# Completion signalling for the ring of broadcast C rows in the Mamba phase

A Trainium2 kernel in raw Bass, reviewed for correctness before it was run.

## The reference

~~~python
import numpy as np
import jax
import jax.numpy as jnp
def _softmax(x, axis=-1):
    return jax.nn.softmax(x, axis=axis)
def _gelu(x):
    return jax.nn.gelu(x, approximate=True)
def _silu(x):
    return jax.nn.silu(x)
def _sigmoid(x):
    return jax.nn.sigmoid(x)
def _layernorm(x, axis=-1, eps=1e-05):
    m = jnp.mean(x, axis=axis, keepdims=True)
    v = jnp.var(x, axis=axis, keepdims=True)
    return (x - m) / jnp.sqrt(v + eps)
def _scatter_add(tgt, idx, src, axis=0):
    return tgt.at[idx].add(src)
def _segment_sum(src, seg, n):
    return jax.ops.segment_sum(src, seg, n)
kernel_name = 'mk_seq_postln_d1_jaxref_r4_8a79c0'
def setup_inputs(seed: int=0):
    np.random.seed(seed)
    _w = jnp.asarray
    def _L0_attn_setup():
        import jax, jax.numpy as jnp
        import numpy as np
        from functools import partial
        B_, L_, H_, DIN_, K_, N_, R_ = (2, 512, 256, 512, 4, 16, 64)
        def _selective_scan(x, delta, A, Bm, Cm, D):
            dA = jnp.exp(jnp.einsum('bld,dn->bldn', delta, A))
            dBx = jnp.einsum('bld,bln->bldn', delta * x, Bm)
            b, l, d, n = dA.shape
            def step(z, inp):
                dA_t, dBx_t, c_t = inp
                z = dA_t * z + dBx_t
                y = jnp.einsum('bdn,bn->bd', z, c_t)
                return (z, y)
            z0 = jnp.zeros((b, d, n), x.dtype)
            _, ys = jax.lax.scan(step, z0, (jnp.moveaxis(dA, 1, 0), jnp.moveaxis(dBx, 1, 0), jnp.moveaxis(Cm, 1, 0)))
            y = jnp.moveaxis(ys, 0, 1)
            return y + x * D
        key = jax.random.key(seed)
        ks = jax.random.split(key, 9)
        s = lambda f: 1.0 / f ** 0.5
        A = jnp.tile(jnp.arange(1, N_ + 1, dtype=jnp.float32)[None, :], (DIN_, 1))
        return {'hidden_states': jax.random.normal(ks[0], (B_, L_, H_), jnp.float32), 'w_in': jax.random.normal(ks[1], (2 * DIN_, H_), jnp.float32) * s(H_), 'w_conv': jax.random.normal(ks[2], (DIN_, 1, K_), jnp.float32) * s(DIN_), 'w_xproj': jax.random.normal(ks[3], (R_ + 2 * N_, DIN_), jnp.float32) * s(DIN_), 'w_dt': jax.random.normal(ks[4], (DIN_, R_), jnp.float32) * s(R_), 'b_dt': jnp.zeros((DIN_,), jnp.float32), 'A_log': jnp.log(A), 'D': jnp.ones((DIN_,), jnp.float32), 'w_out': jax.random.normal(ks[5], (H_, DIN_), jnp.float32) * s(DIN_)}
    _L0_attn_in = _L0_attn_setup()
    def _L0_ffn_setup():
        import jax, jax.numpy as jnp
        import numpy as np
        NUM_HEADS = 16
        TOP_K = 2
        key = jax.random.key(seed)
        ks = jax.random.split(key, 5)
        B, S, D, E = (4, 512, 256, 8)
        scale = 0.02
        return {'x': jax.random.normal(ks[0], (B, S, D), dtype=jnp.float32), 'W_qkv': jax.random.normal(ks[1], (D, 3 * D), dtype=jnp.float32) * scale, 'b_qkv': jnp.zeros((3 * D,), dtype=jnp.float32), 'W_gate': jax.random.normal(ks[2], (D, E), dtype=jnp.float32) * scale, 'b_gate': jnp.zeros((E,), dtype=jnp.float32), 'W_experts': jax.random.normal(ks[3], (E, D, D), dtype=jnp.float32) * scale, 'b_experts': jnp.zeros((E, D), dtype=jnp.float32)}
    _L0_ffn_in = _L0_ffn_setup()
    _d = {'L0_attn_hidden_states': _L0_attn_in['hidden_states'], 'L0_attn_w_in': _L0_attn_in['w_in'], 'L0_attn_w_conv': _L0_attn_in['w_conv'], 'L0_attn_w_xproj': _L0_attn_in['w_xproj'], 'L0_attn_w_dt': _L0_attn_in['w_dt'], 'L0_attn_b_dt': _L0_attn_in['b_dt'], 'L0_attn_A_log': _L0_attn_in['A_log'], 'L0_attn_D': _L0_attn_in['D'], 'L0_attn_w_out': _L0_attn_in['w_out'], 'L0_ffn_W_qkv': _L0_ffn_in['W_qkv'], 'L0_ffn_b_qkv': _L0_ffn_in['b_qkv'], 'L0_ffn_W_gate': _L0_ffn_in['W_gate'], 'L0_ffn_b_gate': _L0_ffn_in['b_gate'], 'L0_ffn_W_experts': _L0_ffn_in['W_experts'], 'L0_ffn_b_experts': _L0_ffn_in['b_experts']}
    _x0 = _d['L0_attn_hidden_states']
    _d['L0_attn_hidden_states'] = jax.random.normal(jax.random.fold_in(jax.random.key(seed), 1), (8, 1024, 256), dtype=_x0.dtype)
    del _x0
    return _d
def reference(L0_attn_hidden_states, L0_attn_w_in, L0_attn_w_conv, L0_attn_w_xproj, L0_attn_w_dt, L0_attn_b_dt, L0_attn_A_log, L0_attn_D, L0_attn_w_out, L0_ffn_W_qkv, L0_ffn_b_qkv, L0_ffn_W_gate, L0_ffn_b_gate, L0_ffn_W_experts, L0_ffn_b_experts):
    def _L0_attn_ref(hidden_states, w_in, w_conv, w_xproj, w_dt, b_dt, A_log, D, w_out):
        import jax, jax.numpy as jnp
        import numpy as np
        from functools import partial
        B_, L_, H_, DIN_, K_, N_, R_ = (2, 512, 256, 512, 4, 16, 64)
        def _selective_scan(x, delta, A, Bm, Cm, D):
            dA = jnp.exp(jnp.einsum('bld,dn->bldn', delta, A))
            dBx = jnp.einsum('bld,bln->bldn', delta * x, Bm)
            b, l, d, n = dA.shape
            def step(z, inp):
                dA_t, dBx_t, c_t = inp
                z = dA_t * z + dBx_t
                y = jnp.einsum('bdn,bn->bd', z, c_t)
                return (z, y)
            z0 = jnp.zeros((b, d, n), x.dtype)
            _, ys = jax.lax.scan(step, z0, (jnp.moveaxis(dA, 1, 0), jnp.moveaxis(dBx, 1, 0), jnp.moveaxis(Cm, 1, 0)))
            y = jnp.moveaxis(ys, 0, 1)
            return y + x * D
        b, l, h = hidden_states.shape
        d_in, n = A_log.shape
        hs_res = hidden_states @ w_in.T
        hs, res = (hs_res[..., :d_in], hs_res[..., d_in:])
        xc = jnp.moveaxis(hs, 1, 2)
        xc = jax.lax.conv_general_dilated(xc, w_conv, window_strides=(1,), padding=[(K_ - 1, 0)], dimension_numbers=('NCH', 'OIH', 'NCH'), feature_group_count=d_in)
        hs = jax.nn.silu(jnp.moveaxis(xc, 1, 2))
        A = -jnp.exp(A_log)
        x_dbl = hs @ w_xproj.T
        dt, Bm, Cm = (x_dbl[..., :R_], x_dbl[..., R_:R_ + n], x_dbl[..., R_ + n:])
        delta = jax.nn.softplus(dt @ w_dt.T + b_dt)
        y = _selective_scan(hs, delta, A, Bm, Cm, D)
        y = y * jax.nn.silu(res)
        return y @ w_out.T
    def _L0_ffn_ref(x, W_qkv, b_qkv, W_gate, b_gate, W_experts, b_experts):
        import jax, jax.numpy as jnp
        import numpy as np
        NUM_HEADS = 16
        TOP_K = 2
        B, S, D = x.shape
        H = NUM_HEADS
        hd = D // H
        E = W_gate.shape[-1]
        qkv = (x @ W_qkv + b_qkv).reshape(B, S, 3, H, hd)
        q, k, v = (qkv[:, :, 0], qkv[:, :, 1], qkv[:, :, 2])
        attn = jnp.einsum('bqhd,bkhd->bhqk', q, k) / jnp.sqrt(jnp.asarray(hd, x.dtype))
        attn = jax.nn.softmax(attn, axis=-1)
        attn_out = jnp.einsum('bhqk,bkhd->bqhd', attn, v).reshape(B, S, D)
        gate = jax.nn.softmax(x @ W_gate + b_gate, axis=-1)
        top_g, top_i = jax.lax.top_k(gate, TOP_K)
        combine = jnp.sum(jax.nn.one_hot(top_i, E, dtype=x.dtype) * top_g[..., None], axis=2)
        expert_out = jnp.einsum('bsd,edf->bsef', x, W_experts) + b_experts
        moe_out = jnp.einsum('bsef,bse->bsf', expert_out, combine)
        return attn_out + moe_out
    x = L0_attn_hidden_states
    x = _layernorm(x + _L0_attn_ref(x, L0_attn_w_in, L0_attn_w_conv, L0_attn_w_xproj, L0_attn_w_dt, L0_attn_b_dt, L0_attn_A_log, L0_attn_D, L0_attn_w_out), axis=-1)
    x = _layernorm(x + _L0_ffn_ref(x, L0_ffn_W_qkv, L0_ffn_b_qkv, L0_ffn_W_gate, L0_ffn_b_gate, L0_ffn_W_experts, L0_ffn_b_experts), axis=-1)
    return x
_drawn_inputs = setup_inputs
def setup_inputs(seed=0):
    import zlib
    import numpy as np
    out = dict(_drawn_inputs(seed))
    spreads = {'L0_attn_b_dt': (0.0, 2.0),
     'L0_attn_D': (1.0, 0.6),
     'L0_ffn_b_qkv': (0.0, 0.1),
     'L0_ffn_b_gate': (0.0, 0.1),
     'L0_ffn_b_experts': (0.0, 0.329)}
    factors = {'L0_attn_w_xproj': 8.0,
     'L0_attn_w_dt': 8.0,
     'L0_attn_A_log': 28.819,
     'L0_ffn_W_qkv': 5.679}
    for name, (base, spread) in spreads.items():
        noise = np.random.default_rng([zlib.crc32(name.encode()), seed]).standard_normal(out[name].shape)
        drawn = base * np.exp(spread * noise) if base else spread * noise
        out[name] = jnp.asarray(drawn.astype(out[name].dtype))
    for name, factor in factors.items():
        out[name] = (out[name] * factor).astype(out[name].dtype)
    return out
~~~

## The kernel before

This version failed with a semaphore race:

~~~text
SemaphoreRace: Pool (I-667) waits for semaphore $134 c_row_loaded >= 16, which can be met by SP (I-73) (incremented it to 16) and also by SP (I-81) (incremented it to 64): on hardware the wait may pass after either.
~~~

Parts that the change does not touch are left out, as marked.

~~~python
from contextlib import ExitStack
import concourse.bass as bass
from concourse import mybir
F32 = mybir.dt.float32
BF16 = mybir.dt.bfloat16
F32R = mybir.dt.float32r
ALU = mybir.AluOpType
ACT = mybir.ActivationFunctionType
AX = mybir.AxisListType
P = 128
NB = 8
T = 1024
TT = T // P
H = 256
KH = H // P
DIN = 512
M = DIN // P
NS = 16
R = 64
KC = 4
PAD = KC - 1
HALF = 512
HEADS = 16
HD = H // HEADS
E = 8
QR = 6 * HD
QPART = (0, 0, 1, 1, 0, 2)
KPART = (0, 1, 0, 1, 2, 0)
QM = QR + 3
CRING = 4
VC = 32
EPS = 1e-5
def ds(start, n):
    return bass.ds(start, n)
def layer_norm_stats(dve, stats, ln, chain, value):
    mean_e, mean_o, dev_e, dev_o = (stats[:, :, i] for i in (1, 4, 2, 5))
    dve.tensor_tensor(ln[:, 0, :], mean_e, mean_o, ALU.add).then_inc(chain, 1)
    dve.tensor_tensor(ln[:, 2, :], mean_e, mean_o, ALU.subtract).then_inc(chain, 1)
    dve.tensor_tensor(ln[:, 1, :], dev_e, dev_o, ALU.add).then_inc(chain, 1)
    dve.wait_ge(chain, value(3))
    dve.scalar_tensor_tensor(out=ln[:, 2, :], in0=ln[:, 2, :], scalar=0.25, in1=ln[:, 2, :],
                             op0=ALU.mult, op1=ALU.mult).then_inc(chain, 1)
    dve.tensor_scalar(ln[:, 0, :], ln[:, 0, :], -0.5, None, ALU.mult).then_inc(chain, 1)
    dve.wait_ge(chain, value(4))
    return dve.scalar_tensor_tensor(out=ln[:, 1, :], in0=ln[:, 1, :], scalar=1.0 / H, in1=ln[:, 2, :],
                                    op0=ALU.mult, op1=ALU.add)
def mamba_phase(nc, d):
    with ExitStack() as ctx:
        def sb(name, shape, dt=F32):
            return ctx.enter_context(nc.sbuf_tensor(name, shape, dt))
        def sem(name):
            return ctx.enter_context(nc.semaphore(name))
        ps = ctx.enter_context(nc.psum_tensor("ps1", [P, 8, HALF], F32))
        def pair(i):
            return ps[:, 2 * i:2 * i + 2, :].rearrange("p a b -> p (a b)")
        w_in = sb("w_in", [P, 2, KH, 2 * DIN], F32R)
        w_xp = sb("w_xp", [P, M, R + 2 * NS])
        w_dt = sb("w_dt", [R, DIN])
        w_out = sb("w_out", [P, M, H])
        w_conv = sb("w_conv", [P, M, KC])
        b_dt = sb("b_dt", [P, M])
        d_col = sb("d_col", [P, M])
        a_col = sb("a_col", [P, M, NS])
        ident = sb("ident1", [P, P])
        d_diag = sb("d_diag", [P, M, P])
        row_sel = sb("row_sel", [3 * 2 * NS, NS, P], BF16)
        one_col = sb("one_col1", [P, 1])
        xT = sb("xT", [P, 2, KH, T], F32R)
        x_nat = sb("x_nat", [P, TT, H])
        h_raw = sb("h_raw", [P, M, PAD + T])
        hs = sb("hs", [P, M, T])
        s_res = sb("s_res", [P, M, T])
        bc_parts = sb("bc_parts", [3 * 2 * NS, T], BF16)
        bc_mid = sb("bc_mid", [2 * NS, T], BF16)
        delta = sb("delta", [P, M, T])
        u = sb("u", [P, M, T])
        dt, bc_rest, bc_full = u[0:R, 0, :], u[0:2 * NS, 1, :], u[R:R + 2 * NS, 2, :]
        dA = sb("dA", [P, 2, T])
        raw_w = dA
        raw_x = [h_raw[:, k, PAD:PAD + T] for k in range(KH)]
        sp_t = sb("sp_t", [P, 2, T])
        z = sb("z", [P, 2, T])
        zC = sb("zC", [P, 2, T])
        c_rows = sb("c_rows", [P, CRING, T])
        sp_x = c_rows[:, CRING - 2:CRING, :]
        conv = (z[:, 0, :], z[:, 1, :], sp_t[:, 0, :], sp_t[:, 1, :])
        sp_e = (dA[:, 0, :], dA[:, 1, :], zC[:, 0, :], zC[:, 1, :])
        sp_l = (h_raw[:, 2, PAD:PAD + T], h_raw[:, 3, PAD:PAD + T], sp_x[:, 0, :], sp_x[:, 1, :])
        sp_d = (sp_t[:, 0, :], sp_t[:, 1, :], z[:, 0, :], z[:, 1, :])
        yg = sb("yg", [P, M, T])
        stats = sb("stats1", [P, TT, 6])
        ln = sb("ln1", [P, 3, TT])
        eps_col = sb("eps_col1", [P, 1])
        rstd = sb("rstd1", [P, TT])
        s_wi = sem("w_in_loaded")
        s_w = sem("weights_loaded1")
        s_const = sem("constants_ready1")
        s_a = sem("a_exp_done")
        s_wh = sem("w_in_high_part")
        s_ws = sem("w_in_split")
        s_xt = sem("xT_loaded")
        s_xh = sem("xT_high_part")
        s_xl = sem("xT_low_part")
        s_xn = sem("x_loaded")
        s_in = sem("in_proj_done")
        s_ev = sem("in_proj_taken")
        s_cv = sem("conv_step")
        s_cvd = sem("conv_done")
        s_cvp = sem("conv_step_pool")
        s_cvpd = sem("conv_done_pool")
        s_hs = sem("hs_done")
        s_xp = sem("x_proj_done")
        s_dt = sem("dt_taken")
        s_bcs = sem("bc_split_step")
        s_bc = sem("bc_parts_done")
        s_dtp = sem("dt_proj_done")
        s_abs = sem("abs_done")
        s_relu = sem("relu_done")
        s_exp = sem("exp_done")
        s_ln = sem("log_done")
        s_spc = sem("softplus_step")
        s_dl = sem("delta_done")
        s_spp = sem("softplus_step_pool")
        s_dlp = sem("delta_done_pool")
        s_u = sem("u_done")
        s_b = sem("b_rows_ready")
        s_cf = sem("c_full_ready")
        s_cw = sem("c_written")
        s_cl = sem("c_row_loaded")
        s_da = sem("dA_ready")
        s_dbx = sem("dBx_ready")
        s_z = sem("z_ready")
        s_zc = sem("zC_ready")
        s_y = sem("zC_added")
        s_yg = sem("y_gated")
        s_o = sem("out_proj_done")
        s_r = sem("residual_added")
        s_lns = sem("ln1_step")
        s_ve = sem("mean_var_done")
        s_lv = sem("log_var_done")
        s_rs = sem("rstd_done")
        s_xc = sem("x1_centred")
        s_x1 = sem("x1_done")
        s_st = sem("x1_stored")
        TERMS = tuple((k, w, x) for k in range(KH) for w, x in ((0, 0), (0, 1), (1, 0)))
        block = ctx.enter_context(nc.Block())
        UNITS = M // 2 * NS
        CONSTS = M + 4
        WEIGHTS = 16 * 9
        ORDER = (2, 3, 0, 1)
        CONV_END = ORDER[1:] + ORDER[:1]
        @block.sync
        def _(sp):
            def load_xT(b):
                for k in range(KH):
                    sp.dma_start(raw_x[k], d["xT"][ds(b, 1), k * P:(k + 1) * P, :].rearrange("o p t -> p (o t)")).then_inc(s_xt, 16)
            def load_x(b):
                sp.dma_start(x_nat[:, :, :], d["x"][ds(b, 1)].rearrange("o (t p) h -> p (o t) h", p=P)).then_inc(s_xn, 16)
            def store_x1(b):
                sp.wait_ge(s_x1, (b + 1) * TT)
                sp.dma_start(d["x1"][ds(b, 1)].rearrange("o (t p) h -> p (o t) h", p=P), x_nat[:, :, :]).then_inc(s_st, 16)
            sp.dma_start(raw_w[:, :, :], d["w_in"].rearrange("(k p) n -> p k n", p=P)).then_inc(s_wi, 16)
            load_xT(0)
            for dst, src in ((w_xp, d["w_xp"]), (w_out, d["w_out"])):
                sp.dma_start(dst[:, :, :], src.rearrange("(k p) n -> p k n", p=P)).then_inc(s_w, 16)
            sp.dma_start(w_dt[:, :], d["w_dt"]).then_inc(s_w, 16)
            for dst, src in ((w_conv, d["w_conv"]), (a_col, d["a_log"]), (row_sel, d["row_sel"])):
                sp.dma_start(dst[:, :, :], src).then_inc(s_w, 16)
            for dst, src in ((b_dt, d["b_dt"]), (d_col, d["d"]), (ident, d["ident"])):
                sp.dma_start(dst[:, :], src).then_inc(s_w, 16)
            load_x(0)
            def next_xT(b):
                sp.wait_ge(s_cvd, (b + 1) * (M - 1))
                sp.wait_ge(s_cvpd, b + 1)
                load_xT(b + 1)
            def next_x(b):
                store_x1(b)
                sp.wait_ge(s_st, (b + 1) * 16)
                load_x(b + 1)
            def c_to_all(b):
                sp.wait_ge(s_cf, b + 1)
                sp.dma_start(d["c"], bc_full[NS:2 * NS, :]).then_inc(s_cw, 16)
                sp.wait_ge(s_cw, (b + 1) * 16)
                def load_row(mp, g, k):
                    i = b * UNITS + g * CRING + (mp * NS + k)
                    sp.wait_ge(s_zc, i * 2 + 2)
                    sp.dma_start(c_rows[:, k, :], d["c"][ds(g * CRING + k, 1), :].broadcast_to([P, T])).then_inc(s_cl, 16)
                for k in range(CRING):
                    if k == CRING - 2:
                        sp.wait_ge(s_dl, (b + 1) * (M - 1))
                        sp.wait_ge(s_dlp, b + 1)
                    load_row(0, 0, k)
                for mp in range(M // 2):
                    with sp.Fori(1 - mp, NS // CRING) as g:
                        for k in range(CRING):
                            load_row(mp, g, k)
            next_xT(0)
            c_to_all(0)
            with sp.Fori(0, NB - 2) as b:
                next_xT(b + 1)
                c_to_all(b + 1)
                next_x(b)
            c_to_all(NB - 1)
            next_x(NB - 2)
            store_x1(NB - 1)
            sp.wait_ge(s_st, NB * 16)
        @block.gpsimd
        def _(pool):
            pool.sem_inc(s_zc, 8)
            pool.memset(h_raw[:, :, 0:PAD], 0.0).then_inc(s_const, 1)
            pool.memset(one_col[:, :], 1.0).then_inc(s_const, 1)
            pool.memset(eps_col[:, :], EPS).then_inc(s_const, 1)
            pool.wait_ge(s_w, WEIGHTS)
            for m in range(M):
                pool.tensor_scalar(d_diag[:, m, :], ident[:, :], d_col[:, m:m + 1], None, ALU.mult).then_inc(s_const, 1)
            pool.wait_ge(s_a, 1)
            pool.tensor_scalar(a_col[:, :, :], a_col[:, :, :], -1.0, None, ALU.mult).then_inc(s_const, 1)
            pool.wait_ge(s_const, CONSTS)
            def conv_pool(b):
                m = ORDER[0]
                at = b * (2 * KC - 3)
                pool.wait_ge(s_ev, b * (2 * M) + 1)
                for j in range(KC):
                    tap = sp_x[:, j % 2, :] if j else conv[m]
                    weight = w_conv[:, m, j:j + 1].broadcast_to([P, T])
                    mult = pool.tensor_tensor(tap, h_raw[:, m, j:j + T], weight, ALU.mult)
                    if j:
                        mult.then_inc(s_cvp, 1)
                        pool.wait_ge(s_cvp, at + (2 * j - 1))
                        pool.tensor_tensor(conv[m], conv[m], tap, ALU.add).then_inc(s_cvp if j < KC - 1 else s_cvpd, 1)
                        if j < KC - 1:
                            pool.wait_ge(s_cvp, at + 2 * j)
            def softplus_pool(b):
                m = M - 1
                ones = one_col[:, :].broadcast_to([P, T])
                pool.wait_ge(s_exp, b * M + 1)
                pool.tensor_tensor(sp_d[m], sp_e[m], ones, ALU.add).then_inc(s_spp, 1)
                pool.wait_ge(s_spp, b * 4 + 1)
                pool.tensor_tensor(sp_d[m], sp_d[m], ones, ALU.subtract).then_inc(s_spp, 1)
                pool.wait_ge(s_spp, b * 4 + 2)
                pool.tensor_tensor(sp_d[m], sp_e[m], sp_d[m], ALU.subtract).then_inc(s_spp, 1)
                pool.wait_ge(s_spp, b * 4 + 3)
                pool.wait_ge(s_ln, b * M + 1)
                pool.tensor_tensor(sp_d[m], sp_l[m], sp_d[m], ALU.add).then_inc(s_spp, 1)
                pool.wait_ge(s_spp, b * 4 + 4)
                pool.wait_ge(s_relu, b * M + (m + 1))
                pool.tensor_tensor(delta[:, m, :], delta[:, m, :], sp_d[m], ALU.add).then_inc(s_dlp, 1)
            with pool.Fori(0, NB) as b:
                conv_pool(b)
                softplus_pool(b)
                for m in range(M):
                    if m < M - 1:
                        pool.wait_ge(s_dl, b * (M - 1) + (m + 1))
                    else:
                        pool.wait_ge(s_dlp, b + 1)
                    if m == 2:
                        pool.wait_ge(s_cw, (b + 1) * 16)
                    pool.tensor_tensor(u[:, m, :], delta[:, m, :], hs[:, m, :], ALU.mult).then_inc(s_u, 1)
                for mp in range(M // 2):
                    with pool.Fori(0, NS // CRING) as n4:
                        for k in range(CRING):
                            i = b * UNITS + n4 * CRING + (mp * NS + k)
                            for mi in range(2):
                                pool.wait_ge(s_z, i * 2 + (mi + 3))
                                pool.wait_ge(s_cl, i * 16 + 16)
                                pool.wait_ge(s_y, i * 2 + (mi + 1))
                                pool.tensor_tensor(zC[:, mi, :], z[:, mi, :], c_rows[:, k, :], ALU.mult).then_inc(s_zc, 1)
        @block.tensor
        def _(pe):
            pe.sem_inc(s_y, 2)
            pe.wait_ge(s_ws, 1)
            def sel_of(n):
                return row_sel[:, ds(n, 1), :].rearrange("p o c -> p (o c)")
            def rows(i, n):
                for mi in range(2):
                    pe.wait_ge(s_z, i * 2 + (mi + 1))
                    for half in range(2):
                        mm = pe.matmul(ps[:, 4 + 2 * mi + half, :], sel_of(n), bc_parts[:, half * HALF:(half + 1) * HALF],
                                       start=True, stop=True)
                    mm.then_inc(s_b, 1)
            def add(i, mi, first=False, last=False):
                pe.wait_ge(s_zc, i * 2 + (mi + 9))
                for half in range(2):
                    mm = pe.matmul(ps[:, 2 * mi + half, :], ident[:, :], zC[:, mi, half * HALF:(half + 1) * HALF],
                                   start=first, stop=last, skip_group_check=True)
                mm.then_inc(s_y, 1)
            def d_times_hs(mp, mi, half, first):
                pe.matmul(ps[:, 2 * mi + half, :], d_diag[:, 2 * mp + mi, :],
                          hs[:, 2 * mp + mi, half * HALF:(half + 1) * HALF], start=first, stop=False, skip_group_check=True)
            def in_proj(m, to):
                for half in range(2):
                    for i, (k, w, x) in enumerate(TERMS):
                        mm = pe.matmul(ps[:, 2 * to + half, :], w_in[:, w, k, m * P:(m + 1) * P],
                                       xT[:, x, k, half * HALF:(half + 1) * HALF], start=(i == 0), stop=(i == len(TERMS) - 1))
                mm.then_inc(s_in, 1)
            def out_proj(b):
                for t in range(TT):
                    for m in range(M):
                        mm = pe.matmul(ps[:, (6 if t < 4 else 4) + t % 4 // 2, (t % 2) * H:(t % 2 + 1) * H],
                                       yg[:, m, t * P:(t + 1) * P], w_out[:, m, :], start=(m == 0), stop=(m == M - 1))
                    if t % 4 == 3:
                        mm.then_inc(s_o, 1)
            def first_in_proj(b):
                pe.wait_ge(s_xl, (b + 1) * KH)
                pe.wait_ge(s_z, b * (2 * UNITS) + 1)
                in_proj(ORDER[0], ORDER[0])
            def batch(b, first, last):
                pe.wait_ge(s_z, b * (2 * UNITS) + 2)
                for j, m in enumerate(ORDER):
                    if j == 2 and not first:
                        pe.wait_ge(s_yg, b * M)
                    if j:
                        in_proj(m, m)
                pe.wait_ge(s_ev, b * (2 * M) + 3)
                in_proj(M, 0)
                pe.wait_ge(s_ev, b * (2 * M) + 4)
                in_proj(M + 1, 1)
                if first:
                    pe.wait_ge(s_w, WEIGHTS)
                    pe.wait_ge(s_const, CONSTS)
                for j, m in enumerate(CONV_END):
                    pe.wait_ge(s_hs, b * M + (j + 1))
                    for half in range(2):
                        mm = pe.matmul(ps[0:R + 2 * NS, 4 + half, :], w_xp[:, m, :], hs[:, m, half * HALF:(half + 1) * HALF],
                                       start=(j == 0), stop=(j == M - 1))
                mm.then_inc(s_xp, 1)
                pe.wait_ge(s_dt, b + 1)
                for m in range(M):
                    if m in (1, 2):
                        pe.wait_ge(s_ev, b * (2 * M) + (M + m))
                    if m == M - 1:
                        pe.wait_ge(s_bcs, b * 3 + 2)
                        pe.wait_ge(s_cf, b + 1)
                    for half in range(2):
                        mm = pe.matmul(ps[:, 2 * ((m + 3) % M) + half, :], w_dt[:, m * P:(m + 1) * P],
                                       dt[:, half * HALF:(half + 1) * HALF], start=True, stop=True)
                    mm.then_inc(s_dtp, 1)
                pe.wait_ge(s_abs, b * M + 2)
                pe.wait_ge(s_relu, b * M + 2)
                in_proj(M + 2, 0)
                pe.wait_ge(s_abs, b * M + 3)
                pe.wait_ge(s_relu, b * M + 3)
                in_proj(M + 3, 1)
                pe.wait_ge(s_abs, (b + 1) * M)
                pe.wait_ge(s_relu, (b + 1) * M)
                if not first:
                    out_proj(b - 1)
                pe.wait_ge(s_bc, b + 1)
                for mp in range(M // 2):
                    i0 = b * UNITS + mp * NS
                    if not mp:
                        for mi in range(2):
                            pe.wait_ge(s_ev, b * (2 * M) + (M + 3 + mi))
                            for half in range(2):
                                d_times_hs(mp, mi, half, True)
                            if mi == 0:
                                if not first:
                                    pe.wait_ge(s_r, b * 2)
                                rows(i0, 0)
                    else:
                        for n in range(6):
                            rows(i0 + n + 1, n + 1)
                            for mi in range(2):
                                if n == 0:
                                    pe.wait_ge(s_yg, b * M + (mi + 1))
                                add(i0 + n, mi, first=(n == 0))
                            if 1 <= n <= 4:
                                d_times_hs(mp, (n - 1) // 2, (n - 1) % 2, False)
                    with pe.Fori(3 if mp else 0, NS // 2 - 1) as n2:
                        for k in range(2):
                            n = n2 * 2 + k
                            rows(i0 + n + 1, n + 1)
                            add(i0 + n, 0)
                            add(i0 + n, 1)
                    for n in (NS - 2, NS - 1):
                        if n == NS - 2:
                            rows(i0 + n + 1, n + 1)
                        elif not mp:
                            rows(i0 + n + 1, 0)
                        elif not last:
                            first_in_proj(b + 1)
                        for mi in range(2):
                            add(i0 + n, mi, last=(n == NS - 1))
            first_in_proj(0)
            batch(0, True, False)
            with pe.Fori(1, NB - 1) as b:
                batch(b, False, False)
            batch(NB - 1, False, True)
            pe.wait_ge(s_yg, NB * M)
            pe.wait_ge(s_z, NB * 2 * UNITS + 2)
            out_proj(NB - 1)
        @block.scalar
        def _(act):
            def high_x(b):
                for k in range(KH):
                    act.wait_ge(s_xt, (b + 1) * (16 * KH))
                    act.activation(xT[:, 0, k, :], raw_x[k], ACT.Copy).then_inc(s_xh, 1)
            high_x(0)
            act.wait_ge(s_w, WEIGHTS)
            act.activation(a_col[:, :, :], a_col[:, :, :], ACT.Exp).then_inc(s_a, 1)
            act.wait_ge(s_const, CONSTS)
            def gate_silu(b, m):
                act.wait_ge(s_in, b * (2 * M) + (M + m + 1))
                act.activation(s_res[:, m, :], pair(m % 2), ACT.Silu).then_inc(s_ev, 1)
            def conv_silu(b, j):
                act.wait_ge(*((s_cvd, b * (M - 1) + (j + 1)) if j < M - 1 else (s_cvpd, b + 1)))
                act.activation(hs[:, CONV_END[j], :], conv[CONV_END[j]], ACT.Silu).then_inc(s_hs, 1)
            def inv_std(b):
                act.wait_ge(s_ve, b + 1)
                act.activation(rstd[:, :], ln[:, 1, :], ACT.Ln, bias=eps_col[:, :]).then_inc(s_lv, 1)
                act.wait_ge(s_lv, b + 1)
                act.activation(rstd[:, :], rstd[:, :], ACT.Exp, scale=-0.5).then_inc(s_rs, 1)
            def ln_out(b, first, last):
                act.wait_ge(s_rs, b + 1)
                for t in range(first, last):
                    act.activation(x_nat[:, t, :], x_nat[:, t, :], ACT.Identity, bias=ln[:, 0, t:t + 1]).then_inc(s_xc, 1)
                for t in range(first, last):
                    act.wait_ge(s_xc, b * TT + (t + 1))
                    act.activation(x_nat[:, t, :], x_nat[:, t, :], ACT.Copy, scale=rstd[:, t:t + 1]).then_inc(s_x1, 1)
            def decays(b, mp, n2):
                for k in range(2):
                    i = b * UNITS + n2 * 2 + (mp * NS + k)
                    for mi in range(2):
                        m = 2 * mp + mi
                        act.wait_ge(s_z, i * 2 + (mi + 1))
                        act.activation(dA[:, mi, :], delta[:, m, :], ACT.Exp,
                                       scale=a_col[:, m, ds(n2 * 2 + k, 1)]).then_inc(s_da, 1)
            def batch(b, first, last):
                for j, m in enumerate(ORDER):
                    act.wait_ge(s_in, b * (2 * M) + (j + 1))
                    act.activation(h_raw[:, m, PAD:PAD + T], pair(m), ACT.Copy).then_inc(s_ev, 1)
                conv_silu(b, 0)
                conv_silu(b, 1)
                gate_silu(b, 0)
                conv_silu(b, 2)
                gate_silu(b, 1)
                conv_silu(b, 3)
                act.wait_ge(s_xp, b + 1)
                act.activation(dt, pair(2)[0:R, :], ACT.Copy).then_inc(s_dt, 1)
                act.wait_ge(s_bcs, b * 3 + 2)
                act.activation(bc_full, pair(2)[R:R + 2 * NS, :], ACT.Copy).then_inc(s_cf, 1)
                for m in range(M):
                    act.wait_ge(s_dtp, b * M + (m + 1))
                    pr = pair((m + 3) % M)
                    act.activation(sp_e[m], pr, ACT.Abs, bias=b_dt[:, m:m + 1]).then_inc(s_abs, 1)
                for m in (M - 1, 0, 1, 2):
                    act.wait_ge(s_abs, b * M + (m + 1))
                    act.activation(sp_e[m], sp_e[m], ACT.Exp, scale=-1.0).then_inc(s_exp, 1)
                for j, m in enumerate((M - 1, 0, 1, 2)):
                    act.wait_ge(s_exp, b * M + (j + 1))
                    act.activation(sp_l[m], sp_e[m], ACT.Ln, bias=one_col[:, :]).then_inc(s_ln, 1)
                gate_silu(b, 2)
                gate_silu(b, 3)
                if not last:
                    act.wait_ge(s_in, (b + 1) * (2 * M))
                    high_x(b + 1)
                act.wait_ge(s_dl, b * (M - 1) + 2)
                with act.Fori(0, NS // 2) as n2:
                    decays(b, 0, n2)
                if not first:
                    inv_std(b - 1)
                act.wait_ge(s_dl, (b + 1) * (M - 1))
                act.wait_ge(s_dlp, b + 1)
                for n2 in range(4):
                    decays(b, 1, n2)
# ... lines 466 to 476 left out
        def _(dve):
# ... lines 478 to 538 left out
            def ln_stats(b):
                dve.wait_ge(s_lns, b * (TT + 5) + TT)
                layer_norm_stats(dve, stats, ln, s_lns, lambda k: b * (TT + 5) + (TT + k)).then_inc(s_ve, 1)
            def scan(b, mp, n):
                i = b * UNITS + n + mp * NS
                dve.wait_ge(s_u, b * M + (2 * mp + 2))
                for mi in range(2):
                    dve.wait_ge(s_b, i * 2 + (mi + 1))
                    dve.tensor_tensor(pair(2 + mi), u[:, 2 * mp + mi, :], pair(2 + mi), ALU.mult).then_inc(s_dbx, 1)
                for mi in range(2):
                    dve.wait_ge(s_dbx, i * 2 + (mi + 1))
                    dve.wait_ge(s_da, i * 2 + (mi + 1))
                    dve.wait_ge(s_zc, i * 2 + (mi + 7))
                    dve.tensor_tensor_scan(z[:, mi, :], dA[:, mi, :], pair(2 + mi), 0.0,
                                           ALU.mult, ALU.add).then_inc(s_z, 1)
            def gate(b, mp):
                dve.wait_ge(s_y, b * (M * NS) + ((mp + 1) * 2 * NS + 2))
                for mi in range(2):
                    dve.tensor_tensor(yg[:, 2 * mp + mi, :], s_res[:, 2 * mp + mi, :], pair(mi), ALU.mult).then_inc(s_yg, 1)
            def batch(b, first, last):
                conv_dve(b)
# ... lines 560 to 592 left out
def attention_phase(nc, d):
    with ExitStack() as ctx:
        def sb(name, shape, dt=F32):
            return ctx.enter_context(nc.sbuf_tensor(name, shape, dt))
        def sem(name):
            return ctx.enter_context(nc.semaphore(name))
        ps = ctx.enter_context(nc.psum_tensor("ps2", [P, 8, HALF], F32))
        def pair(i):
            return ps[:, 2 * i:2 * i + 2, :].rearrange("p a b -> p (a b)")
        GV = H + E
        QUARTERS = P // VC
# ... lines 604 to 697 left out
        WEIGHTS = 16 * 5
        CONSTS = 4
        PRE = 2
        EU = TT * E // 2
        EARLY = tuple(u for u in range(13, EU) if u % 2 or u in (16, 20, 22, 24, 26, 28))
        EBANK = tuple((u + 4) % 8 if u < 8 else 4 + u % 3 for u in range(EU))
        EPREV = tuple(max((v for v in range(u) if EBANK[v] == EBANK[u]), default=None) for u in range(EU))
        TERMS = tuple((k, w, x) for k in range(KH) for w, x in ((0, 0), (0, 1), (1, 0)))
        block = ctx.enter_context(nc.Block())
        @block.sync
        def _(sp):
            def load_x(b):
                sp.dma_start(x_in[:, :, :], d["x1"][ds(b, 1)].rearrange("o (t p) h -> p (o t) h", p=P)).then_inc(s_x, 16)
            load_x(0)
            sp.dma_start(ident[:, :], d["ident"]).then_inc(s_wq, 16)
            sp.dma_start(raw_qk, d["w_qk"].rearrange("(k p) n -> p k n", p=P)).then_inc(s_wq, 16)
            sp.dma_start(b_qk[:, :], d["b_qk"]).then_inc(s_wq, 16)
            for dst, src in ((raw_vg, d["w_vg"]), (raw_e, d["w_e"])):
                sp.dma_start(dst, src.rearrange("(k p) n -> p k n", p=P)).then_inc(s_w, 16)
            for dst, src in ((b_e, d["b_e"]), (b_vg, d["b_vg"].broadcast_to([P, GV]))):
                sp.dma_start(dst[:, :], src).then_inc(s_w, 16)
            sp.dma_start(low[:, :, :], d["low"]).then_inc(s_w, 16)
# ... lines 720 to 735 left out
            def max_rows(b, h):
                sp.wait_ge(s_mr, b * HEADS + h + 2)
                for part in range(3):
                    sp.dma_start(q_st[QR + part:QR + part + 1, ds(h, 1), :].rearrange("p o (c q) -> p (o c) q", q=P),
                                 m_rows[part * TT:(part + 1) * TT, :]).then_inc(s_md, 16)
            def store_out(b):
                sp.wait_ge(s_y, (b + 1) * TT)
                sp.dma_start(d["out"][ds(b, 1)].rearrange("o (t p) h -> p (o t) h", p=P), att[:, :, :]).then_inc(s_done, 16)
            store_parts(0)
            load_stacks(0)
# ... lines 746 to 760 left out
        def _(pool):
# ... lines 762 to 772 left out
            with pool.Fori(0, NB) as b:
# ... lines 774 to 782 left out
                with pool.Fori(0, HEADS) as h:
                    pool.wait_ge(s_ve, (b + 1) * TT)
                    for first, last in ((0, 5), (5, TT)):
                        pool.wait_ge(s_pv, (b * HEADS + h) * TT + last)
                        pool.tensor_copy(v_h[:, first:last, 0:HD], v_all[:, first:last, ds(h * HD, HD)]).then_inc(s_vh, 1)
        @block.tensor
        def _(pe):
            pe.wait_ge(s_wq, 16 * 3)
            def head(stack, rows, h, first, n):
                return stack[0:rows, ds(h, 1), first:first + n].rearrange("p o c -> p (o c)")
            def scores(b, h, qt, half):
                g = b * HEADS + h
# ... lines 795 to 1034 left out
        def _(dve):
# ... lines 1036 to 1084 left out
            def normalise(b, h):
                g = b * HEADS + h
                o = ps[:, 7, 0:2 * P].rearrange("p (i j c) -> p i j c", i=2, c=VC)
                to = att[:, :, ds(h * HD, HD)].rearrange("p (j i) c -> p i j c", i=2)
                dve.wait_ge(s_ot, g + 2)
                dve.reciprocal(r_sum[:, :, :, :], o[:, :, :, HD:HD + 1]).then_inc(s_rc, 1)
                dve.wait_ge(s_rc, g + 1)
                dve.tensor_tensor(to, o[:, :, :, 0:HD], r_sum[:, :, :, :].broadcast_to([P, 2, QUARTERS, HD]),
                                  ALU.mult).then_inc(s_nm, 1)
            def step(b, h, before):
# ... lines 1095 to 1135 left out
            def experts(b, late):
# ... lines 1137 to 1141 left out
                dve.wait_ge(s_g, at + 1)
                dve.tensor_tensor(gate[:, :, :], gate[:, :, :], g_one[:, 0, :].unsqueeze(2).broadcast_to([P, TT, E]),
                                  ALU.subtract).then_inc(s_gl, 1)
                dve.wait_ge(s_ge, b + 1)
# ... lines 1146 to 1148 left out
                dve.wait_ge(s_g, at + 3)
                dve.tensor_tensor(gate[:, :, :], gate[:, :, :], g_one[:, 2, :].unsqueeze(2).broadcast_to([P, TT, E]),
                                  ALU.mult).then_inc(s_g, 1)
                dve.wait_ge(s_g, at + 4)
                other = gate[:, :, :].unsqueeze(2).broadcast_to([P, TT, E, E])
                own = gate[:, :, :].unsqueeze(3).broadcast_to([P, TT, E, E])
                dve.tensor_tensor(g_cmp[:, 0, :, :, :], other, own, ALU.is_equal).then_inc(s_g, 1)
                dve.tensor_tensor(g_cmp[:, 1, :, :, :], other, own, ALU.is_gt)
                dve.wait_ge(s_g, at + 5)
                dve.tensor_tensor(g_cmp[:, 0, :, :, :], g_cmp[:, 0, :, :, :],
                                  low[:, :, :].unsqueeze(1).broadcast_to([P, TT, E, E]), ALU.mult).then_inc(s_g, 1)
                dve.wait_ge(s_g, at + 6)
                dve.tensor_tensor(g_cmp[:, 0, :, :, :], g_cmp[:, 0, :, :, :], g_cmp[:, 1, :, :, :], ALU.add).then_inc(s_g, 1)
# ... lines 1162 to 1239 left out
def kernel(**inputs):
# ... lines 1241 to 1251 left out
    for n in range(NS):
        row_sel[:, n, n, :] = 1.0
    low = np.broadcast_to(np.tril(np.ones((E, E), np.float32), -1), (P, E, E))
    arrays = {
        "x": x, "xT": x.transpose(0, 2, 1),
# ... lines 1257 to 1268 left out
    for name, v in arrays.items():
        v = np.ascontiguousarray(v)
        maps["in_" + name] = v
        d[name] = nc.dram_tensor("in_" + name, v.shape, mybir.dt.from_np(v.dtype), kind="ExternalInput").ap()
    d["out"] = nc.dram_tensor("out", (NB, T, H), F32, kind="ExternalOutput").ap()
    d["x1"] = nc.dram_tensor("x1_scratch", (NB, T, H), F32, kind="Internal").ap()
    d["c"] = nc.dram_tensor("c_scratch", (NS, T), F32, kind="Internal").ap()
    d["qk"] = nc.dram_tensor("qk_scratch", (3, 2 * KH * P, T), BF16, kind="Internal").ap()
# ... lines 1277 to 1280 left out
~~~

## The change

The C rows of the selective scan are written to a DRAM scratch, then broadcast by DMA into a four-slot ring that Pool multiplies with the state. Up to four of these loads can be in flight, so each ring slot now has its own completion semaphore. Pool waits on the semaphore of the slot it is about to read, with a target counted in uses of that slot. The ring, its reuse waits and the arithmetic stay the same.

~~~diff
--- before.py
+++ after.py
@@ -125,9 +125,9 @@
         s_u = sem("u_done")
         s_b = sem("b_rows_ready")
         s_cf = sem("c_full_ready")
         s_cw = sem("c_written")
-        s_cl = sem("c_row_loaded")
+        s_cl = tuple(sem(f"c_row_loaded{k}") for k in range(CRING))
         s_da = sem("dA_ready")
         s_dbx = sem("dBx_ready")
         s_z = sem("z_ready")
         s_zc = sem("zC_ready")
@@ -183,9 +183,9 @@
                 sp.wait_ge(s_cw, (b + 1) * 16)
                 def load_row(mp, g, k):
                     i = b * UNITS + g * CRING + (mp * NS + k)
                     sp.wait_ge(s_zc, i * 2 + 2)
-                    sp.dma_start(c_rows[:, k, :], d["c"][ds(g * CRING + k, 1), :].broadcast_to([P, T])).then_inc(s_cl, 16)
+                    sp.dma_start(c_rows[:, k, :], d["c"][ds(g * CRING + k, 1), :].broadcast_to([P, T])).then_inc(s_cl[k], 16)
                 for k in range(CRING):
                     if k == CRING - 2:
                         sp.wait_ge(s_dl, (b + 1) * (M - 1))
                         sp.wait_ge(s_dlp, b + 1)
@@ -261,9 +261,9 @@
                         for k in range(CRING):
                             i = b * UNITS + n4 * CRING + (mp * NS + k)
                             for mi in range(2):
                                 pool.wait_ge(s_z, i * 2 + (mi + 3))
-                                pool.wait_ge(s_cl, i * 16 + 16)
+                                pool.wait_ge(s_cl[k], (b * (UNITS // CRING) + n4 + mp * (NS // CRING)) * 16 + 16)
                                 pool.wait_ge(s_y, i * 2 + (mi + 1))
                                 pool.tensor_tensor(zC[:, mi, :], z[:, mi, :], c_rows[:, k, :], ALU.mult).then_inc(s_zc, 1)
         @block.tensor
         def _(pe):
~~~

## The check

The check is the build for the chip, then a run in the instruction-level simulator with its race detector on. The run must end, and the outputs must be finite and agree with the reference within bounds. The ways it can end:

A. it passes
B. a data race: two accesses to the same memory (SBUF, PSUM or DRAM) that nothing orders, a PSUM bank conflict among them
C. a semaphore race: a wait that different increments can meet, or an increment or clear that is not ordered with a wait and can change what the wait sees
D. deadlock or hang: instructions wait on each other for ever, whether the build finds the cycle, the simulator stops, or the run times out
E. NaN or inf turns up in an output or on the way
F. wrong values: finite, but they differ from the reference by more than the check allows
G. a read of memory that was never written or still holds another tile's data, or an access out of bounds
H. the build refuses the kernel: no space, an operand or instruction that the hardware rules do not allow, or a check of the builder such as low-precision accumulation
I. the chip stops the program with an error

## The review, before the run

**Counts on the new semaphores.** `UNITS` is 32, so each slot serves 32/4 = 8 units per batch. SP issues, per slot `k`, one `load_row(0, 0, k)`, three from `Fori(1, 4)` and four from `Fori(0, 4)`, which is 8. Pool's target is `(b * 8 + n4 + mp * 4) * 16 + 16`. It starts at 16, reaches 128 at the end of batch 0, continues at 144 and ends at 1024. This matches load for load.

**Can two increments meet one wait?** Unit i+4 is the next load on unit i's slot. SP first waits `s_zc >= 2(i+4)+2 = 2i+10`. Pool starts `s_zc` at 8 and adds two per unit, so 2i+10 is reached only when both products of unit i are complete. Both waits on `s_cl[k]` for unit i stand before its second product in Pool's program. The next increment of that semaphore is therefore ordered after both waits. Each semaphore has one DMA in flight, as the Trainium skill's "DMA: Bandwidth & Descriptors" page demands. The first load of the next batch obeys the same formula, because `i` runs on across batches.

**Overwriting `c_rows`.** Only Pool reads the rows, and the same `s_zc` wait covers reuse. Slots 2 and 3 alias `sp_x`. They hold convolution taps, then `sp_l[2]` and `sp_l[3]`. SP waits for `s_dl >= (b+1)*3` and `s_dlp >= b+1` before loading slot 2, and slot 3 follows in program order. Both readers of the softplus data are then done. In the other direction, Pool has waited for the last loads of slots 2 and 3 before `conv_pool(b+1)` writes taps.

**DRAM scratch `d["c"]`.** Row loads follow `wait_ge(s_cw, (b+1)*16)`. The next batch's write waits on `s_cf`. That comes after x_proj, after `conv_silu(b, 3)` and so after `s_cvpd`, which Pool raises only after consuming every row of the earlier batch. All four slot semaphores have been waited on by then.

**`bc_full` inside `u[:, 2, :]`.** Pool's `wait_ge(s_cw, ...)` at `m == 2` protects the DMA source. `dt` in `u[:, 0, :]` is safe because `s_exp` follows all four Abs steps and therefore all `s_dtp`.

**Deadlock.** The first four loads need `s_zc` of at most 8, which `sem_inc(s_zc, 8)` supplies. Later loads need only units already loaded. Pool needs `s_z`, `s_cl[k]` and `s_y`, none of which needs a later load. `next_xT(b)` before `c_to_all(b)` waits only for that batch's convolution, whose input was loaded one batch earlier.

**Other counters in the loop.** PE waits `2i+mi+9` on `s_zc` for unit i. The scan waits `2i+mi+7`, which is unit i-1. Pool waits `2i+mi+1` on `s_y`, again unit i-1. All fit their starting offsets; the offset of 2 on `s_z` lies in omitted code but fits every visible wait.

**Build.** Three more semaphores are small beside the 256 on the core, of which some are reserved; the failing one was number 134. The wait expression uses the same register arithmetic as the old one. Both visible uses of `s_cl` are indexed.

**Values.** C stays fp32 through DRAM, and row `g*CRING+k` matches unit `n4*CRING+k`. Every slot is written before it is read. The largest decay coefficient is about exp(79.9), finite in fp32.

**Least trusted place.** In `conv_pool`, `tap = sp_x[:, j % 2, :]` first writes slot 3 with no explicit wait on the completion of Pool's own last `zC` read of that slot. Both are Pool instructions in program order. Each core handles its own partitions, so write-after-read should hold. The same function already relies on in-order completion, because its `j = 0` product raises no semaphore.

The second doubt is code the earlier run may not have reached, since its report concerned the first C wait. The attention phase also shares `s_md` among three DMAs per head, and its waits are among the omitted lines. Nothing visible there contradicts the counts.

Chances: A 0.78, B 0.06, C 0.06, D 0.02, E 0.01, F 0.04, G 0.01, H 0.01, I 0.01.

Forecast: A

## The result

The version failed with a data race.

~~~text
RaceCondition: Single-core race (core 0)
WRITE(c_rows) without proper synchronization with prior op READ(c_rows) which is Pool instruction #93, but this WRITE is only synchronized with Pool instructions through #91.
Prior Instruction I-840 :  PL TensorTensor wait:S[zC_added]>=R[Pool_tmp_837] out=[dt.float32@zC_set+1024:[[2048, 128], [1, 1024]]] in=[dt.float32@z_set+1024:[[2048, 128], [1, 1024]], dt.float32@c_rows_set+3072:[[4096, 128], [1, 1024]]] op=AluOpType.mult  update:S[zC_ready]++1
Current Instruction I-579 :  PL TensorTensor out=[dt.float32@c_rows_set+3072:[[4096, 128], [1, 1024]]] in=[dt.float32@h_raw_set+2055:[[4108, 128], [1, 1024]], dt.float32@w_conv_set+9:[[16, 128], [0, 1024]]] op=AluOpType.mult  update:S[conv_step_pool]++1
~~~

## The repair

A later version passed the same check. Against the failing version:

~~~diff
--- before.py
+++ after.py
@@ -213,18 +213,19 @@
             pool.wait_ge(s_w, WEIGHTS)
             for m in range(M):
                 pool.tensor_scalar(d_diag[:, m, :], ident[:, :], d_col[:, m:m + 1], None, ALU.mult).then_inc(s_const, 1)
             pool.wait_ge(s_a, 1)
             pool.tensor_scalar(a_col[:, :, :], a_col[:, :, :], -1.0, None, ALU.mult).then_inc(s_const, 1)
             pool.wait_ge(s_const, CONSTS)
             def conv_pool(b):
                 m = ORDER[0]
                 at = b * (2 * KC - 3)
+                pool.wait_ge(s_zc, b * (2 * UNITS) + 8)
                 pool.wait_ge(s_ev, b * (2 * M) + 1)
                 for j in range(KC):
                     tap = sp_x[:, j % 2, :] if j else conv[m]
                     weight = w_conv[:, m, j:j + 1].broadcast_to([P, T])
                     mult = pool.tensor_tensor(tap, h_raw[:, m, j:j + T], weight, ALU.mult)
                     if j:
                         mult.then_inc(s_cvp, 1)
                         pool.wait_ge(s_cvp, at + (2 * j - 1))
                         pool.tensor_tensor(conv[m], conv[m], tap, ALU.add).then_inc(s_cvp if j < KC - 1 else s_cvpd, 1)
~~~

## Why

**The two instructions.** The message reports a write after a read on one buffer, both from Pool. `c_rows_set+3072` is slot 3 of `c_rows`, since 3 * 1024 = 3072. The read has `zC_set+1024`, so it is the `mi = 1` product of a unit with `k = 3`: `pool.tensor_tensor(zC[:, mi, :], z[:, mi, :], c_rows[:, k, :], ALU.mult).then_inc(s_zc, 1)`.

The write reads `h_raw_set+2055`. A row of `h_raw` is 1027 elements, so 2055 = 2 * 1027 + 1, which means `m = 2` and `j = 1`. `w_conv_set+9` agrees, since 2 * 4 + 1 = 9. It is `conv_pool` writing `tap = sp_x[:, j % 2, :]`. Because `sp_x = c_rows[:, CRING - 2:CRING, :]`, `sp_x[:, 1, :]` is slot 3.

**Why nothing orders them.** In Pool's program the last product of a batch is unit 31, `mi = 1`, whose slot is 31 mod 4 = 3. The next trip starts `conv_pool`, which waits only on `s_ev`, issues the `j = 0` product and then overwrites slot 3.

That `s_ev` increment is an ACT copy of the first in-projection. PE issues `first_in_proj(b + 1)` at `n == NS - 1`, after the adds of unit 30 and ahead of the adds of unit 31, so it does not follow the last product.

The strongest fact Pool holds about its own progress comes from its last product's wait, `pool.wait_ge(s_y, i * 2 + (mi + 1))`. In the first batch it asks for 64. PE starts `s_y` at 2, so 62 adds are done, through unit 30, `mi = 1`. That add waited for `s_zc` 30 * 2 + 1 + 9 = 70 = 8 + 62, the completion of product (30, 1). The two products of unit 31 remain open. If the read is product (31, 1), #93, then (30, 1) is #91, which is the tool's "only synchronized with Pool instructions through #91".

**Origin.** The change to `s_cl` did not create this fault: the text of `conv_pool` is the same before and after. The earlier run was stopped by a wait for 16 on `s_cl`, which is the wait of unit 0, before any second batch. Splitting the semaphore let the run go further. The failing run reports no semaphore race.

**Repair.** One line is added: `pool.wait_ge(s_zc, b * (2 * UNITS) + 8)`. With `2 * UNITS` = 64 and the initial `pool.sem_inc(s_zc, 8)`, it asks for 8 in the first trip, met at once, and 72 in the second, which needs all 64 products. Later increments of `s_zc` come from Pool itself after the wait, so none can meet it early. The products it waits for are already issued and need nothing Pool does later, so it adds no cycle.

It is a real completion wait and removes the reported gap rather than hiding it. Slot 2 did not need it: its last reader is product (30, 1), already covered. The other lines of the diff are context, and the repaired version passed.

**Not settled.** The numbering rule behind #91 and #93 is not shown. Visible Pool compute operations give 88 through the first batch's products and would give 168 through the second's. The first batch therefore fits best, with a small remainder unexplained. The contribution of left-out lines to the ordering is known only through the tool's verdict.

## On a chip

Probably only the checker objects, but this is not run on a chip. The Trainium skill's "GPSIMD Engine Reference" says each Q7 core serves its own 16 partitions of every instruction and starts the next one once its share of the previous is done; both accesses cover the same partitions, and the `j = 0` product lies between them. The stale read it reports concerns partitions that a different core wrote, which is not the case here.

## The review in hindsight

The review found the exact place, `tap = sp_x[:, j % 2, :]` writing slot 3 after Pool's own last `zC` read, named it least trusted, and then gave B only 0.06. The step that went wrong is "Both are Pool instructions in program order. Each core handles its own partitions, so write-after-read should hold." That argues about the chip, while the check asks for a wait.

The support offered was "The same function already relies on in-order completion, because its `j = 0` product raises no semaphore." That case differs. Pool waits on `s_cvp`, raised by the later `j = 1` product, before using `conv[m]`, and the checker lets such a wait cover earlier Pool compute instructions. Before the slot 3 write no wait covers the last product.

The code itself showed the need. Inside `conv_pool`, `pool.wait_ge(s_cvp, at + 2 * j)` orders Pool against Pool before slot 3 is rewritten at `j = 3`. Under "Overwriting `c_rows`" the review, for this direction, checked only that Pool "has waited for the last loads", not that its own reads had completed.

The counts on the new per-slot semaphores were right, and the failing run raised nothing against them.

## What to carry to other kernels

When a buffer is an alias of another, list the last reader under the old name and the first writer under the new one, across the loop's back edge as well, and find the wait between them. Here the checker did not accept program order on Pool as that wait. After a fix to one reported race, trace the code the earlier run never reached, since the first report can hide later ones. In this check a wait on a later Pool compute instruction's increment covered the earlier Pool compute instructions, and program order without a wait did not. Do not extend that to DMAs, whose completions are not ordered by the engine that issues them, or to an increment placed on a nop.
